# A change to a kernel

A Trainium2 kernel in raw Bass. Each change is traced through the code before it is run; then its result is given, and at the end why.

## The inputs

From the reference program:

~~~python
kernel_name = 'mk_flamingo_gated_d4_seqx_r4_61c94e'
~~~

The reference program's inputs, by name, type and shape:

~~~text
x: float32 [2, 1024, 256]
ctx_1024: float32 [2, 154, 256]
mask_BxS2_bk0: bool [2, 154]
g_xattn: float32 [4]
g_ffn: float32 [4]
L0_xattn_w_q: float32 [256, 256]
L0_xattn_w_k: float32 [256, 256]
L0_xattn_w_v: float32 [256, 256]
L0_ffn_Wr: float32 [256, 8]
L0_ffn_W1: float32 [8, 256, 1024]
L0_ffn_b1: float32 [8, 1024]
L0_ffn_W2: float32 [8, 1024, 256]
L0_ffn_b2: float32 [8, 256]
L1_xattn_ln_x_g: float32 [256]
L1_xattn_ln_x_b: float32 [256]
L1_xattn_ln_l_g: float32 [256]
L1_xattn_ln_l_b: float32 [256]
L1_xattn_q_gamma: float32 [64]
L1_xattn_k_gamma: float32 [64]
L1_xattn_W_q: float32 [256, 256]
L1_xattn_W_kv: float32 [256, 512]
L1_xattn_W_out: float32 [256, 256]
L1_xattn_b_out: float32 [256]
L1_ffn_W1: float32 [8, 256, 512]
L1_ffn_b1: float32 [8, 512]
L1_ffn_W3: float32 [8, 256, 512]
L1_ffn_b3: float32 [8, 512]
L1_ffn_W2: float32 [8, 512, 256]
L1_ffn_b2: float32 [8, 256]
L1_ffn_Wg: float32 [256, 8]
L1_ffn_bg: float32 [8]
L1_ffn_Wf: float32 [256, 256]
L1_ffn_bf: float32 [256]
L2_xattn_w_sim: float32 [768]
L2_xattn_b_sim: float32 [1]
L2_xattn_W_qv: float32 [1024, 256]
L2_xattn_b_qv: float32 [256]
L2_ffn_gate_w: float32 [8, 256]
L2_ffn_gate_b: float32 [8]
L2_ffn_rms_w: float32 [8]
L2_ffn_w1: float32 [8, 256, 512]
L2_ffn_b1: float32 [8, 512]
L2_ffn_w2: float32 [8, 512, 256]
L2_ffn_b2: float32 [8, 256]
L3_xattn_ln_g: float32 [256]
L3_xattn_ln_b: float32 [256]
L3_xattn_Wq: float32 [256, 1024]
L3_xattn_Wkv: float32 [256, 2048]
L3_xattn_Wm: float32 [256, 1024]
L3_xattn_Wo: float32 [1024, 256]
L3_xattn_bo: float32 [256]
L3_ffn_wg: float32 [32, 256]
L3_ffn_w1: float32 [32, 256, 256]
L3_ffn_w2: float32 [32, 256, 256]
L3_ffn_w3: float32 [32, 256, 256]
L3_ffn_sw1: float32 [256, 256]
L3_ffn_sw2: float32 [256, 256]
L3_ffn_sw3: float32 [256, 256]
~~~

## The kernel

This version passes the check below. Parts that the changes do not touch are left out, as marked.

~~~python
from contextlib import ExitStack, contextmanager
import concourse.bass as bass
from concourse import mybir
F32 = mybir.dt.float32
F32R = mybir.dt.float32r
I32 = mybir.dt.int32
U32 = mybir.dt.uint32
ALU = mybir.AluOpType
ACT = mybir.ActivationFunctionType
AX = mybir.AxisListType
P = 128
BATCH, SEQ, D = 2, 1024, 256
TOKENS = BATCH * SEQ
TILES = TOKENS // P
BATCH_TILES = SEQ // P
DC = D // P
CTX = 154
CTX_FIRST = 78
CHUNKS = ((0, CTX_FIRST), (CTX_FIRST, CTX - CTX_FIRST))
# ... lines 20 to 22 left out
    def __init__(self, engine, sem, first=0):
        self.engine, self.sem, self.first, self.n = engine, sem, first, 0
# ... lines 25 to 47 left out
def row_statistics(dve, chip, sem, first, source, twice=False):
# ... lines 49 to 55 left out
def aggregate(dve, sem, first, stats, mean, inv_std, small, twice=False):
# ... lines 57 to 62 left out
    step = Steps(dve, sem, first + 3)
# ... lines 64 to 80 left out
def turn_act(act, chip, s, psum, scale=None, bias=None):
# ... lines 82 to 94 left out
        self.staged, self.turned, self.turned_read = sem(f"{stage}_staged"), sem(f"{stage}_turned"), sem(f"{stage}_turned_read")
def scope(nc, stack, stage, clear=True):
    def sb(name, shape, dtype=F32):
        return stack.enter_context(nc.sbuf_tensor(f"{stage}_{name}", shape, dtype))
# ... lines 99 to 101 left out
    def sem(name):
        semaphores.append(nc.alloc_semaphore(name=f"{stage}_{name}"))
        return semaphores[-1]
# ... lines 105 to 113 left out
        sb, _, _ = scope(nc, stack, "chip", clear=False)
# ... lines 115 to 124 left out
        self.xn = sb("xn", [P, TILES, D])
        self.before = sb("before", [P, P])
        self.ident = sb("ident", [P, P])
        self.ones = sb("ones", [P, P])
        self.gates = sb("gates", [P, 8])
# ... lines 130 to 133 left out
        sb, psum, sem = scope(nc, stack, "setup")
        turned = psum("turned", [P, 4, 512])
        loaded, made, ident_made, ctx_turned, ctx_kept, tanh_done = (
            sem(n) for n in ("loaded", "made", "ident_made", "ctx_turned", "ctx_kept", "tanh_done"))
# ... lines 138 to 179 left out
        sb, psum, sem = scope(nc, stack, "l0a")
# ... lines 181 to 183 left out
        values = sb("values", [P, BATCH, 2, D])
# ... lines 185 to 187 left out
        neg_max, total, factor = sb("neg_max", [P, 2]), sb("total", [P, 2]), sb("factor", [P, 2])
# ... lines 189 to 194 left out
        values_done, values_kept, norm_steps, staged, turned, xt_kept = (sem(n) for n in (
            "values_done", "values_kept", "norm_steps", "staged", "turned", "xt_kept"))
        scored, maxed, exped, probs_turned, probs_kept, out_done, dve_steps = (sem(n) for n in (
            "scored", "maxed", "exped", "probs_turned", "probs_kept", "out_done", "dve_steps"))
# ... lines 199 to 240 left out
            def run(i, more):
                for u in range(BATCH):
                    pe.wait_ge(xt_kept, i * 2 + (u + 1))
                    for c in range(DC):
                        ins = pe.matmul(pb[:, u, 0:CTX], xt[:, u, c, :], keys[:, c, u * CTX:(u + 1) * CTX],
                                        start=c == 0, stop=c == DC - 1)
                    ins.then_inc(scored, 1)
                if more:
                    turn(i + 1)
                for u in range(BATCH):
                    pe.wait_ge(exped, i * 2 + (u + 1))
                    for c, (row, rows) in enumerate(CHUNKS):
                        ins = pe.transpose(pc[0:rows, u, c * P:(c + 1) * P], probs[:, u, row:row + rows], chip.ident[:])
                    ins.then_inc(probs_turned, 1)
                for u in range(BATCH):
                    pe.wait_ge(probs_kept, i * 4 + (2 * u + 2))
                    for c, (row, rows) in enumerate(CHUNKS):
                        ins = pe.matmul(pd[:, u, 0:D], probs_t[0:rows, u, c, :], values[0:rows, u, c, :],
                                        start=c == 0, stop=c == 1)
                    ins.then_inc(out_done, 1)
# ... lines 261 to 272 left out
            def run(i, more):
                for u in range(BATCH):
                    act.wait_ge(maxed, i * 2 + (u + 1))
                    act.activation(probs[:, u, :], pb[:, u, 0:CTX], ACT.Exp, bias=neg_max[:, u:u + 1],
                                   accum_out=total[:, u:u + 1]).then_inc(exped, 1)
                if more:
                    keep(i + 1)
# ... lines 280 to 295 left out
            def run(i, more):
                for u in range(BATCH):
                    dve.wait_ge(scored, i * 2 + (u + 1))
                    dve.tensor_reduce(neg_max[:, u:u + 1], pb[:, u, 0:CTX], AX.X, ALU.max, negate=True).then_inc(maxed, 1)
                if more:
                    normalize(i + 1)
                for u in range(BATCH):
                    dve.wait_ge(probs_turned, i * 2 + (u + 1))
                    for c, (row, rows) in enumerate(CHUNKS):
                        dve.tensor_copy(probs_t[0:rows, u, c, :], pc[0:rows, u, c * P:(c + 1) * P]).then_inc(probs_kept, 1)
                for u in range(BATCH):
                    t = i + u * BATCH_TILES
                    step = Steps(dve, dve_steps, i * 6 + 3 * u)
                    step(dve.reciprocal(factor[:, u:u + 1], total[:, u:u + 1]))
                    step(dve.tensor_scalar(factor[:, u:u + 1], factor[:, u:u + 1], chip.gates[:, 0:1], None, ALU.mult))
                    dve.wait_ge(out_done, i * 2 + (u + 1))
                    step(dve.scalar_tensor_tensor(tile_of(chip.x, t), pd[:, u, 0:D], factor[:, u:u + 1], tile_of(chip.x, t),
                                                  ALU.mult, ALU.add))
            normalize(0)
            steps(dve, run)
def spread(ap, n):
    return ap.unsqueeze(2).to_broadcast([ap.shape[0], ap.shape[1], n])
def choose(dve, step, scores, onehot, order, value, best, drop):
    n = scores.shape[2]
    step(dve.tensor_reduce(value, scores, AX.X, ALU.max))
    step(dve.tensor_tensor(onehot, scores, spread(value, n), ALU.is_equal))
    step(dve.tensor_tensor(onehot, onehot, order, ALU.mult))
    step(dve.tensor_reduce(best, onehot, AX.X, ALU.max))
    step(dve.tensor_tensor(onehot, onehot, spread(best, n), ALU.is_equal))
    if drop:
        step(dve.scalar_tensor_tensor(scores, onehot, -drop, scores, ALU.mult, ALU.add))
# ... lines 327 to 340 left out
    experts = tiles.shape[1]
# ... lines 342 to 348 left out
def routing_constants(pool, sem, order, restart, thresholds, ascending):
    experts = order.shape[2]
    step = 1 if ascending else -1
    pool.iota(order, [[0, TILES], [step, experts]], base=1 if ascending else experts, channel_multiplier=0,
              allow_small_or_imprecise_dtypes=True).then_inc(sem, 1)
    if thresholds is not None:
        pool.iota(thresholds, [[0, experts], [P, TILES]], base=0, channel_multiplier=0,
                  allow_small_or_imprecise_dtypes=True).then_inc(sem, 1)
    pool.iota(restart, [[0, experts], [1, TILES]], base=0, channel_multiplier=0,
              allow_small_or_imprecise_dtypes=True).then_inc(sem, 1)
# ... lines 359 to 362 left out
        yield engine.snap(g, min_val=1, max_val=max_tiles)
# ... lines 364 to 368 left out
TABLE_CHUNK = 8
def table_constants(pool, sem, lanes, columns, ids):
    iota = dict(allow_small_or_imprecise_dtypes=True)
    pool.iota(lanes, [[1, P]], base=0, channel_multiplier=0).then_inc(sem, 1)
    pool.iota(columns, [[1, columns.shape[1]]], base=0, channel_multiplier=0).then_inc(sem, 1)
    pool.iota(ids, [[0, ids.shape[1] // TILES], [P, TILES]], base=-TOKENS, channel_multiplier=1, **iota).then_inc(sem, 1)
def show_slots(dve, step, sem, place, slot, lane, column, lanes, columns, ids, at_column, of_token, at_lane):
    entries, width = place.shape[1], columns.shape[1]
# ... lines 377 to 384 left out
def invert_slots(pe, out, at_lane, values, ready=None):
# ... lines 386 to 389 left out
        ins = pe.matmul(out, at_lane[:, n, :], values[:, n, :], start=n == 0, stop=n == entries - 1)
    return ins
def token_table(dve, step, sums, own, spare, table):
    step(dve.scalar_tensor_tensor(spare, sums, 0.0, own.to_broadcast([P, sums.shape[1]]), ALU.is_equal, ALU.mult))
    step(dve.scalar_tensor_tensor(table, sums, float(TOKENS), spare, ALU.add, ALU.add))
def l0_ffn(nc, chip, I):
    E, F = 8, 1024
    FC = F // P
# ... lines 398 to 400 left out
    SLOT_TILES = MAX_TILES + 3
    rows = nc.dram_tensor("l0f_rows", [TOKENS + P, D], F32, kind="Internal").ap()
    sums = nc.dram_tensor("l0f_sums", [TOKENS + P, D], F32, kind="Internal").ap()
    with ExitStack() as stack:
        sb, psum, sem = scope(nc, stack, "l0f")
# ... lines 406 to 410 left out
        logits, exps, chosen, product = (sb(n, [P, TILES, E]) for n in ("logits", "exps", "chosen", "product"))
        order = sb("order", [P, TILES, E])
        restart, thresholds, rank, upto, compare = (sb(n, [P, E, TILES]) for n in ("restart", "thresholds", "rank", "upto", "compare"))
        best, weight, place = (sb(n, [P, TILES]) for n in ("best", "weight", "place"))
        tiles, ends = sb("tiles", [P, E]), sb("ends", [P, E])
        tile_counts, all_tiles = sb("tile_counts", [P, E], I32), sb("all_tiles", [P, 1], I32)
        slot, lane, column_of = (sb(n, [P, TILES], I32) for n in ("slot", "lane", "column_of"))
        lanes, columns, ids, own = sb("lanes", [P, P], I32), sb("columns", [P, SLOT_TILES], I32), sb("ids", [P, TILES]), sb("own", [P, 1])
        at_column, of_token = sb("at_column", [P, TILES, SLOT_TILES]), sb("of_token", [P, TILES, SLOT_TILES], F32R)
        at_lane = sb("at_lane", [P, TILES, P], F32R)
        spare, table = sb("spare", [P, SLOT_TILES]), sb("table", [P, SLOT_TILES], I32)
        in_index, out_index = sb("in_index", [P, 1], I32), sb("out_index", [P, 1], I32)
# ... lines 423 to 426 left out
        p_xt = psum("p_xt", [P, 512])
        p_hidden = psum("p_hidden", [P, HB, 512])
        p_y = psum("p_y", [P, 512])
        turn = TurnSemaphores(sem, "t")
# ... lines 431 to 435 left out
        all_stored, indexed, taken = sem("all_stored"), sem("indexed"), sem("taken")
# ... lines 437 to 607 left out
def l1_ffn(nc, chip, I):
    E, F, K = 8, 512, 2
    FC = F // P
    MAX_TILES = K * TILES + E - 1
    SLOT_TILES = MAX_TILES + 3
    ENTRIES = K * TILES
    rows = nc.dram_tensor("l1f_rows", [TOKENS + P, D], F32, kind="Internal").ap()
    outs = nc.dram_tensor("l1f_outs", [K * TOKENS + P, D], F32, kind="Internal").ap()
    with ExitStack() as stack:
        sb, psum, sem = scope(nc, stack, "l1f")
# ... lines 618 to 622 left out
        logits, exps, chosen = (sb(n, [P, TILES, E]) for n in ("logits", "exps", "chosen"))
        picked, product = sb("picked", [P, K, TILES, E]), sb("product", [P, K, TILES, E])
        order = sb("order", [P, TILES, E])
        restart, thresholds, rank, upto, compare = (sb(n, [P, E, TILES]) for n in ("restart", "thresholds", "rank", "upto", "compare"))
        best, total = sb("best", [P, TILES]), sb("total", [P, TILES])
        place, weight = sb("place", [P, ENTRIES]), sb("weight", [P, K, TILES])
        tiles, ends = sb("tiles", [P, E]), sb("ends", [P, E])
        tile_counts, all_tiles = sb("tile_counts", [P, E], I32), sb("all_tiles", [P, 1], I32)
        slot, lane, column_of = (sb(n, [P, ENTRIES], I32) for n in ("slot", "lane", "column_of"))
        lanes, columns, ids, own = sb("lanes", [P, P], I32), sb("columns", [P, SLOT_TILES], I32), sb("ids", [P, ENTRIES]), sb("own", [P, 1])
        at_column, of_token = sb("at_column", [P, ENTRIES, SLOT_TILES]), sb("of_token", [P, ENTRIES, SLOT_TILES], F32R)
# ... lines 634 to 906 left out
def l2_attention(nc, chip, I):
    with ExitStack() as stack:
# ... lines 909 to 918 left out
        tile_min, batch_min, shift, sums, inv_sums = sb("tile_min", [P, 2]), sb("batch_min", [1, 2]), sb("shift", [P, 2]), sb("sums", [P, 2]), sb("inv_sums", [P, 2])
# ... lines 920 to 1163 left out
def l2_ffn(nc, chip, I):
    E, F = 8, 512
# ... lines 1166 to 1168 left out
    with ExitStack() as stack:
# ... lines 1170 to 1177 left out
        best, root, weight, other = (sb(n, [P, TILES]) for n in ("best", "root", "weight", "other"))
# ... lines 1179 to 1181 left out
        p_h, p_y, p_s = psum("p_h", [P, FC, 512]), psum("p_y", [P, 2, 512]), psum("p_s", [P, 2, 512])
# ... lines 1183 to 1220 left out
        def _(pe):
# ... lines 1222 to 1235 left out
            def run(i, more):
                first = more
                def make_hidden(n):
# ... lines 1239 to 1245 left out
                    for f in range(FC):
                        pe.wait_ge(h_kept, at * FC + (f + 1))
                        for c in range(DC):
                            columns = slice(c * F + f * P, c * F + (f + 1) * P)
# ... lines 1250 to 1298 left out
        def _(dve):
# ... lines 1300 to 1336 left out
            def run(i, more):
                for n in range(2 * BLOCKS):
                    at = i * (2 * BLOCKS) + n
                    for f in range(FC):
                        dve.wait_ge(h_kept, at * FC + (f + 1 + FC))
                        dve.tensor_tensor(hidden_lo[:, n % 2, f, :], hidden[:, f, :], hidden_hi[:, n % 2, f, :].bitcast(F32),
                                          ALU.subtract).then_inc(lo_made, 1)
                    if n >= 1:
                        add_up(i, n - 1)
                    if n == 1:
                        split_weights(i * 2 + 1, 1)
                    if n == BLOCKS + 1 and more:
                        split_weights(i * 2 + 2, 0)
                add_up(i, 2 * BLOCKS - 1)
# ... lines 1351 to 1401 left out
class Attention:
# ... lines 1403 to 1444 left out
    def uses_before(self, unit):
        first, each = len(self.first_order), len(self.order)
# ... lines 1447 to 1450 left out
    def last(self, unit):
# ... lines 1452 to 1538 left out
def attention_pe(pe, chip, a, unit, u, uses, project, mask=None, following=True):
    slots = side_slots(bool(a.parts))
# ... lines 1541 to 1546 left out
    def multiply_values(unit, u, n):
# ... lines 1548 to 1555 left out
        slot = n % a.pt_slots
# ... lines 1557 to 1592 left out
def attention_act(act, a, unit, u, uses, scale, project, mask=None, following=True):
    slots = side_slots(bool(a.parts))
# ... lines 1595 to 1620 left out
def keep_part_act(act, a, uses, name, unit, u):
# ... lines 1622 to 1633 left out
    to, columns = (a.q1 if name[0] == "q" else a.k1), part_columns(name)
# ... lines 1635 to 1637 left out
def keep_part_dve(dve, a, uses, name, unit, u):
# ... lines 1639 to 1657 left out
    columns = part_columns(name)
# ... lines 1659 to 1670 left out
def largest(dve, a, unit, n):
# ... lines 1672 to 1674 left out
def attention_dve(dve, chip, a, unit, u, uses, project, following=True):
    slots = side_slots(bool(a.parts))
    for n in range(SLOTS_OF_UNIT):
# ... lines 1678 to 1693 left out
        if a.split:
            slot, rows = n % a.pt_slots, key_chunk(n % 10)[1]
# ... lines 1696 to 1748 left out
def double_parts(sp, a, unit, u):
    for j, name in enumerate(Q_PARTS):
        sp.wait_ge(a.hi_kept, unit * 10 + 2 * (j + 1))
        columns = part_columns(name)
# ... lines 1753 to 1789 left out
def l1_attention(nc, chip, I):
    PAIRS = 2
    INNER = 2 * HEAD * PAIRS
    HEADS = 2 * PAIRS
    CT = 2 * BATCH
    SCALE = HEAD ** -0.5
    OFF = 1e30
    with ExitStack() as kept_stack:
# ... lines 1798 to 1806 left out
        with ExitStack() as stack:
            sb, psum, sem = scope(nc, stack, "l1p")
            w = sb("w", [P, DC, 3 * INNER])
            rows_in, columns = sb("rows_in", [10, P]), sb("columns", [P, 10])
# ... lines 1811 to 1815 left out
            sums, inv, half, value = (sb(n, [P, TILES + CT, 2 * HEADS]) for n in ("sums", "inv", "half", "value"))
# ... lines 1817 to 1853 left out
            def _(pe):
# ... lines 1855 to 1877 left out
                def project_tile(n):
# ... lines 1879 to 1883 left out
                    if t < TILES:
                        source, at, first = chip.xt, t * P, 0
                    else:
                        source, at, first = ctxn_t, (t - TILES) // 2 * CTX + CHUNKS[t % 2][0], INNER
# ... lines 1888 to 1910 left out
            def _(act):
# ... lines 1912 to 1927 left out
                def keep_tile(n):
                    t, bank = in_order[n], n % 2
                    rows, first = tile_rows(t), 0 if t < TILES else INNER
# ... lines 1931 to 1956 left out
            def _(dve):
# ... lines 1958 to 1960 left out
                dve.tensor_scalar(gb[:], gb[:], chip.gates[:, 1:2], None, ALU.mult).then_inc(gb_made, 1)
# ... lines 1962 to 1971 left out
                for k in range(CT):
                    rows = tile_rows(TILES + k)
                    dve.tensor_scalar(c_stage[0:rows, k, :], chip.ctx[0:rows, k // 2, k % 2, :], c_mean[0:rows, k:k + 1],
                                      c_inv[0:rows, k:k + 1], ALU.subtract, ALU.mult).then_inc(c_staged, 1)
                def add_squares(n):
                    t = in_order[n]
                    rows, first = tile_rows(t), 0 if t < TILES else INNER
# ... lines 1979 to 1988 left out
                def scale_tile(n):
                    t = in_order[n]
                    rows, first = tile_rows(t), 0 if t < TILES else INNER
                    dve.wait_ge(qk_kept, n + 1)
                    part = qk[0:rows, t, first:2 * INNER].rearrange("p (h d) -> p h d", d=HEAD)
                    dve.tensor_tensor(part, part, spread(inv[0:rows, n, first // HEAD:2 * HEADS], HEAD), ALU.mult).then_inc(scaled, 1)
# ... lines 1995 to 2003 left out
        with ExitStack() as stack:
            sb, psum, sem = scope(nc, stack, "l1a2")
            a = Attention(sb, psum, sem, projected=False, gate=chip.gates[:, 1:2],
# ... lines 2007 to 2010 left out
            def source_of(name, pair, b):
                columns = part_columns(name)
# ... lines 2013 to 2029 left out
            def keep_lo_dve(dve, unit, u, n):
# ... lines 2031 to 2034 left out
                for h in range(2):
                    hi, other = head_rows(h)
                    columns = part_columns(name)
# ... lines 2038 to 2048 left out
            def _(pe):
# ... lines 2050 to 2054 left out
                last = BATCH * PAIRS - 1
# ... lines 2056 to 2087 left out
def l3_attention(nc, chip, I):
    PAIRS = 8
    INNER = 2 * HEAD * PAIRS
    SCALE = HEAD ** -0.5
    with ExitStack() as stack:
# ... lines 2093 to 2097 left out
        a = Attention(sb, psum, sem, projected=True, gate=chip.gates[:, 3:4], split=True)
        turn = TurnSemaphores(sem, "t")
        loaded, norm_steps, gb_made, ln_turned, ln_kept, w_loaded, wo_loaded = (sem(n) for n in (
            "loaded", "norm_steps", "gb_made", "ln_turned", "ln_kept", "w_loaded", "wo_loaded"))
        block = stack.enter_context(nc.Block())
        def load_weights(sp, pair):
            for k, (name, at) in enumerate((("L3_xattn_Wq", 0), ("L3_xattn_Wkv", 0), ("L3_xattn_Wkv", INNER), ("L3_xattn_Wm", 0))):
                sp.dma_start(w[:, k, :, :], I[name].rearrange("(c p) n -> p c n", p=P)[:, :, bass.ds(pair * P + at, P)]).then_inc(w_loaded, 16)
        def load_w_out(sp, pair):
            sp.dma_start(wo[:], I["L3_xattn_Wo"][bass.ds(pair * P, P), :]).then_inc(wo_loaded, 16)
        def project_pe(pe, bank, name, unit, u):
            if name == "q0" and u == 0:
                first = isinstance(unit, int) and unit == 0
                pe.wait_ge(w_loaded, 64 if first else unit * 32 + 96)
            base = u * SEQ
# ... lines 2113 to 2165 left out
        def _(pe):
# ... lines 2167 to 2175 left out
            last = BATCH * PAIRS - 1
# ... lines 2177 to 2190 left out
        def _(dve):
# ... lines 2192 to 2200 left out
            attention_units(dve, PAIRS, lambda unit, u, following: attention_dve(
                dve, chip, a, unit, u, (a.cycle if following else a.last)(unit), project, following=following))
# ... lines 2203 to 2208 left out
            add_bias_pool(pool, chip, turn, gb_made, gb[:])
            pool.wait_ge(gb_made, 1 + BIAS_STEPS)
            pool.wait_ge(a.prepared, a.prepares)
            pool.sem_inc(a.spread_done, 1)
            pool.sem_inc(a.ot_done, 2)
            attention_units(pool, PAIRS, lambda unit, u, following: attention_pool(pool, a, unit, u))
            attention_end(None, None, pool, a, BATCH * PAIRS - 1)
def l3_ffn(nc, chip, I, out):
    E, F, K = 32, 256, 4
# ... lines 2218 to 2259 stand in the diff
        block = stack.enter_context(nc.Block())
# ... lines 2261 to 2273 stand in the diff
                    run(i * 2 + u, u, i, True)
            for u in range(2):
                run(E - 2 + u, u, E // 2 - 1, False)
        @block.sync
        def _(sp):
            sp.dma_start(wg_rows[:], I["L3_ffn_wg"]).then_inc(loaded, 16)
# ... lines 2280 to 2302 stand in the diff
            sp.wait_ge(summed, 48 * E)
            for b in range(BATCH):
                sp.dma_start(out[b], sums[b * SEQ:(b + 1) * SEQ, :]).then_inc(copied, 16)
            sp.wait_ge(copied, 16 * BATCH)
        @block.gpsimd
        def _(pool):
            pool.sem_inc(y_free, 2)
# ... lines 2310 to 2347 stand in the diff
            for c in range(DC):
                ins = pe.transpose(p_y[:, 0, c * E:(c + 1) * E], wg_rows[:, c * P:(c + 1) * P], chip.ident[0:E, 0:E])
            ins.then_inc(wg_turned, 1)
            for t in range(TILES):
                pe.wait_ge(turn.staged, t + 1)
                if t >= TURN_BANKS:
                    pe.wait_ge(turn.turned_read, t + 1 - TURN_BANKS)
                for c in range(DC):
                    ins = pe.transpose(p_h[:, t % TURN_BANKS, c * P:(c + 1) * P], x_ext[:, t, c * P:(c + 1) * P], chip.ident[:])
                ins.then_inc(turn.turned, 1)
            pe.wait_ge(wg_kept, 1)
            for t in range(TILES):
                pe.wait_ge(turn.turned_read, t + 1)
                for c in range(DC):
# ... lines 2362 to 2393 stand in the diff
                        ins = pe.transpose(p_xt[:, c, at:at + n], x_rows[0:n, u, j, c * P:(c + 1) * P], chip.ident[0:n, 0:n])
                ins.then_inc(x_turned, 1)
            def run(e, u, i, more):
                pe.wait_ge(w_loaded[u], i * 48 + 48)
                pe.wait_ge(xt_kept, e * DC + (DC + 1))
                pe.wait_ge(h_kept, e * FC + 1)
                for f in range(FC):
                    for k, w in ((0, w1), (2, w3)):
                        for c in range(DC):
                            ins = pe.matmul(p_h[:, k + f, 0:CAP], w[:, u, c, f * P:(f + 1) * P], xt[:, u, c, :],
                                            start=c == 0, stop=c == DC - 1)
                    ins.then_inc(h_done, 1)
                if more or u == 0:
                    turn_rows(e + 1, 1 - u, i + u)
                pe.wait_ge(y_kept, e * 3 + 1)
                for f, j in ((0, 0), (0, 2), (1, 0), (1, 2), (0, 1), (1, 1)):
                    at, n = PIECES[j]
                    pe.wait_ge(h_kept, e * FC + (f + 2))
                    ins = pe.matmul(p_y[0:n, j // 2, j % 2 * D:j % 2 * D + D], hidden[:, f, at:at + n], w2[:, u, f, :],
                                    start=f == 0, stop=f == FC - 1)
                    if f == FC - 1:
                        ins.then_inc(y_done, 1)
            pe.wait_ge(z_added, TILES)
            pe.sem_inc(y_done, 1)
            turn_rows(0, 0, 0)
            experts(pe, run)
        @block.scalar
        def _(act):
            turn_act(act, chip, turn, p_h)
            act.wait_ge(route_steps, 2)
# ... lines 2424 to 2435 stand in the diff
                    act.wait_ge(h_kept, e * FC + 1)
                    act.activation(silu[:, f, :], p_h[:, f, 0:CAP], ACT.Silu).then_inc(silu_kept, 1)
            experts(act, run)
        @block.vector
        def _(dve):
            row_statistics(dve, chip, norm_steps, 0, chip.x)
            dve.wait_ge(wg_turned, 1)
            dve.tensor_copy(wg[:], p_y[:, 0, 0:DC * E].rearrange("p (c e) -> p c e", c=DC)).then_inc(wg_kept, 1)
            for t in range(TILES):
                dve.tensor_scalar(x_ext[:, t, 0:D], chip.x[:, t, :], chip.mean[:, t:t + 1], chip.inv_std[:, t:t + 1],
                                  ALU.subtract, ALU.mult).then_inc(turn.staged, 1)
            dve.wait_ge(routed, 1)
            step = Steps(dve, route_steps)
            p_logits = p_y[:, 1, :].rearrange("p (t e) -> p t e", e=E)
            step(dve.tensor_reduce(best[:], p_logits, AX.X, ALU.max))
            step(dve.tensor_tensor(scores[:], p_logits, spread(best[:], E), ALU.subtract))
            dve.wait_ge(exped, 1)
            step(dve.tensor_reduce(total[:], scores[:], AX.X, ALU.add))
# ... lines 2454 to 2474 stand in the diff
            dve.sem_inc(weighed, 1)
            dve.wait_ge(ranked, 1)
            within, tile_total = (p_y[:, n, :].rearrange("p (e t) -> p e t", e=E) for n in range(2))
            ranks_dve(dve, step, rank[:], upto[:], within, tile_total, restart[:])
# ... lines 2479 to 2505 stand in the diff
                    dve.tensor_copy(xt[:, u, c, :], p_xt[:, c, 0:CAP]).then_inc(xt_kept, 1)
            def keep_meta(e, u, free):
                dve.wait_ge(x_turned, e + 1)
                dve.wait_ge(y_free, free)
                rows = PIECES[2][1]
                of_expert = bass.ds(e + WEIGHTS_AT, 1)
                dve.tensor_copy(token_index[:, u, 0:2], x_rows[:, u, 0:2, TOKEN_AT])
# ... lines 2513 to 2518 stand in the diff
                    dve.wait_ge(y_done, e * 3 + 1)
                    dve.tensor_tensor(hidden[:, f, :], silu[:, f, :], p_h[:, 2 + f, 0:CAP], ALU.mult).then_inc(h_kept, 1)
                if more or u == 0:
                    keep_xt(e + 1, 1 - u)
                dve.wait_ge(y_free, e + 1)
                dve.wait_ge(y_done, e * 3 + 3)
                rows = PIECES[2][1]
                dve.wait_ge(meta_kept, e + 1)
                dve.tensor_scalar(y_rows[0:rows, u, 2, :], p_y[0:rows, 1, 0:D], row_weight[0:rows, u, 2:3], None, ALU.mult).then_inc(y_kept, 1)
                dve.wait_ge(y_done, e * 3 + 4)
                for j in range(2):
                    dve.tensor_scalar(y_rows[:, u, j, :], p_y[:, 0, j * D:(j + 1) * D], row_weight[:, u, j:j + 1], None, ALU.mult
# ... lines 2531 to 2536 stand in the diff
            keep_meta(0, 0, 1)
            experts(dve, run)
def build(nc, I, out):
    with ExitStack() as stack:
        chip = Chip(nc, stack)
        setup(nc, chip, I)
        l0_attention(nc, chip, I)
        l0_ffn(nc, chip, I)
        l1_attention(nc, chip, I)
# ... lines 2546 to 2564 left out
~~~

## The check

Each version is built for the chip and then run in the instruction-level simulator with its race detector on. The run must end, and the outputs must be finite and agree with the reference within bounds. A version can fail by a data race, a semaphore race, a deadlock, NaN or inf, wrong values, a read of memory that it has not written, or a refusal by the build. The simulator fills memory that was never written with NaN and refuses most reads of bytes that still belong to an earlier tile.

## Change 1, to the kernel above

~~~diff
--- before.py
+++ after.py
@@ -2218,42 +2218,51 @@
     G, KEPT_GROUPS = 8, 4
     FC = F // P
     CAP = TOKENS * K * 5 // (E * 4)
-    SLOTS_USED = E * CAP
     PIECES = ((0, P), (P, P), (2 * P, CAP - 2 * P))
+    PIECE_COLUMNS = len(PIECES)
+    TABLE = E * PIECE_COLUMNS
+    ENTRIES = TILES * K
+    COLUMN_CHUNK = 16
     FAR = 65536.0
+    TAKEN, NEVER = -4.0, -9.0
     TOKEN_AT, WEIGHTS_AT, ROW = D, D + 4, D + 4 + E
-    CLEAR = 8
-    CLEARS = SLOTS_USED // (P * CLEAR)
-    slots_x = nc.dram_tensor("l3f_slots_x", [SLOTS_USED + K * TOKENS, ROW], F32, kind="Internal").ap()
-    sums = nc.dram_tensor("l3f_sums", [TOKENS + P * CLEAR, D], F32, kind="Internal").ap()
+    rows = nc.dram_tensor("l3f_rows", [TOKENS + P, ROW], F32, kind="Internal").ap()
+    sums = nc.dram_tensor("l3f_sums", [TOKENS + P, D], F32, kind="Internal").ap()
     with ExitStack() as stack:
         sb, psum, sem = scope(nc, stack, "l3f")
         wg_rows, wg = sb("wg_rows", [E, D]), sb("wg", [P, DC, E])
         sw1, sw3, sw2 = sb("sw1", [P, DC, F]), sb("sw3", [P, DC, F]), sb("sw2", [P, FC, D])
         w1, w3, w2 = sb("w1", [P, 2, DC, F]), sb("w3", [P, 2, DC, F]), sb("w2", [P, 2, FC, D])
-        empty = sb("empty", [P, CLEAR, ROW])
+        empty = sb("empty", [P, ROW])
         x_ext = sb("x_ext", [P, TILES, ROW])
         probs = sb("probs", [P, TILES, E])
-        scores, chosen, product = (sb(n, [P, TILES, E]) for n in ("scores", "chosen", "product"))
-        picked = [sb(f"picked{k}", [P, TILES, E]) for k in range(K)]
-        groups, group_pick, group_kept, group_order = (sb(n, [P, TILES, G]) for n in ("groups", "group_pick", "group_kept", "group_order"))
-        order = sb("order", [P, TILES, E])
+        scores, chosen = sb("scores", [P, TILES, E]), sb("chosen", [P, TILES, E])
+        open_scores, left_scores = sb("open_scores", [P, TILES, E + K]), sb("left_scores", [P, TILES, E + K])
+        groups, left_groups = sb("groups", [P, TILES, G + K]), sb("left_groups", [P, TILES, G + K])
+        largest_groups, largest_scores, places = (sb(n, [P, TILES, 8]) for n in ("largest_groups", "largest_scores", "places"))
+        closed = sb("closed", [P, TILES, G])
         restart, bases, rank, upto = (sb(n, [P, E, TILES]) for n in ("restart", "bases", "rank", "upto"))
         best, total = sb("best", [P, TILES]), sb("total", [P, TILES])
-        weight, place, fits, spare = (sb(n, [P, K, TILES]) for n in ("weight", "place", "fits", "spare"))
-        scatter_index = sb("scatter_index", [P, K, TILES], I32)
+        slot, lane, column_of = (sb(n, [P, TILES, K], I32) for n in ("slot", "lane", "column_of"))
+        lanes, columns, ids, own = sb("lanes", [P, P], I32), sb("columns", [P, TABLE], I32), sb("ids", [P, TILES]), sb("own", [P, 1])
+        of_token = sb("of_token", [P, ENTRIES, TABLE], F32R)
+        at_lane = sb("at_lane", [P, ENTRIES, P], F32R)
+        spare, table = sb("spare", [P, TABLE]), sb("table", [P, TABLE + 2 * PIECE_COLUMNS], I32)
+        in_index = sb("in_index", [P, 2, PIECE_COLUMNS], I32)
         token_index, row_weight = sb("token_index", [P, 2, 3], I32), sb("row_weight", [P, 2, 3])
-        z_silu, z_hidden = sb("z_silu", [P, FC, 512]), sb("z_hidden", [P, FC, 512])
+        z_silu, z_hidden = (chip.xn[:, n:n + 4, :].rearrange("p (f a) d -> p f (a d)", f=FC) for n in (0, 4))
         x_rows, xt = sb("x_rows", [P, 2, 3, ROW]), sb("xt", [P, 2, DC, CAP])
         silu, hidden, y_rows = sb("silu", [P, FC, CAP]), sb("hidden", [P, FC, CAP]), sb("y_rows", [P, 2, 3, D])
         p_xt, p_h, p_y = psum("p_xt", [P, DC, 512]), psum("p_h", [P, 4, 512]), psum("p_y", [P, 2, 512])
         turn = TurnSemaphores(sem, "t")
-        (loaded, s_loaded, zeroed, cleared, constants, norm_steps, wg_turned, wg_kept, routed, exped, chose, ranked, route_steps,
-         placed, scattered, z_done, z_silu_kept, z_kept, z_out, z_added, x_turned, xt_kept, h_done, silu_kept, h_kept, y_done,
-         y_kept, y_free, summed, based, copied, meta_kept, weighed, probs_kept, taken) = (sem(n) for n in (
-            "loaded", "s_loaded", "zeroed", "cleared", "constants", "norm_steps", "wg_turned", "wg_kept", "routed", "exped", "chose",
-            "ranked", "route_steps", "placed", "scattered", "z_done", "z_silu_kept", "z_kept", "z_out", "z_added", "x_turned",
-            "xt_kept", "h_done", "silu_kept", "h_kept", "y_done", "y_kept", "y_free", "summed", "based", "copied", "meta_kept",
+        (loaded, s_loaded, zeroed, constants, norm_steps, wg_turned, wg_kept, routed, exped, chose, ranked,
+         route_steps, rows_kept, columns_shown, tokens_shown, lanes_shown, inverted, tabled, indexed, z_done,
+         z_silu_kept, z_kept, z_out, z_added, x_turned, xt_kept, h_done, silu_kept, h_kept, y_done, y_kept, y_free,
+         summed, based, copied, meta_kept, weighed, probs_kept, taken) = (sem(n) for n in (
+            "loaded", "s_loaded", "zeroed", "constants", "norm_steps", "wg_turned", "wg_kept", "routed", "exped",
+            "chose", "ranked", "route_steps", "rows_kept", "columns_shown", "tokens_shown", "lanes_shown", "inverted",
+            "tabled", "indexed", "z_done", "z_silu_kept", "z_kept", "z_out", "z_added", "x_turned", "xt_kept",
+            "h_done", "silu_kept", "h_kept", "y_done", "y_kept", "y_free", "summed", "based", "copied", "meta_kept",
             "weighed", "probs_kept", "taken"))
         w_loaded = [sem("w_loaded0"), sem("w_loaded1")]
         x_loaded = [sem("x_loaded0"), sem("x_loaded1")]
@@ -2261,13 +2270,6 @@
         def load_expert(sp, e, u):
             for w, name, inner in ((w1, "L3_ffn_w1", DC), (w3, "L3_ffn_w3", DC), (w2, "L3_ffn_w2", FC)):
                 sp.dma_start(w[:, u, :, :], expert(I[name], e).rearrange("(c p) f -> p c f", p=P)).then_inc(w_loaded[u], 16)
-        def slot_rows(slots, rows, e, u):
-            last, n = PIECES[2]
-            return ((slots[bass.ds(e * CAP, 2 * P), :].rearrange("(t p) d -> p t d", p=P), rows[:, u, 0:2, :]),
-                    (slots[bass.ds(e * CAP + last, n), :], rows[0:n, u, 2, :]))
-        def load_rows(sp, e, u):
-            for dram, rows in slot_rows(slots_x, x_rows, e, u):
-                sp.dma_start(rows, dram).then_inc(x_loaded[u], 16)
         def experts(engine, run):
             with engine.Fori(0, E // 2 - 1) as i:
                 for u in range(2):
@@ -2280,23 +2282,20 @@
             for w, name in ((sw1, "L3_ffn_sw1"), (sw3, "L3_ffn_sw3"), (sw2, "L3_ffn_sw2")):
                 sp.dma_start(w[:], I[name].rearrange("(c p) f -> p c f", p=P)).then_inc(s_loaded, 16)
             sp.wait_ge(zeroed, 2)
-            for n in range(CLEARS):
-                rows = slots_x[n * P * CLEAR:(n + 1) * P * CLEAR, :].rearrange("(p n) d -> p (n d)", p=P)
-                sp.dma_start(rows, empty[:].rearrange("p n d -> p (n d)")).then_inc(cleared, 16)
-            sp.dma_start(sums[TOKENS:TOKENS + P * CLEAR, :].rearrange("(p n) d -> p n d", p=P), empty[:, :, 0:D]).then_inc(based, 16)
+            sp.dma_start(rows[TOKENS:TOKENS + P, :], empty[:]).then_inc(rows_kept, 16)
+            sp.dma_start(sums[TOKENS:TOKENS + P, :], empty[:, 0:D]).then_inc(based, 16)
             for u in range(2):
                 load_expert(sp, u, u)
-            sp.wait_ge(placed, K)
-            sp.wait_ge(scattered, 16 * K * TILES)
-            for u in range(2):
-                load_rows(sp, u, u)
+            sp.wait_ge(turn.staged, TILES)
+            sp.wait_ge(weighed, 3)
+            sp.wait_ge(constants, 8)
+            for q in range(4):
+                sp.dma_start(rows[4 * q * P:4 * (q + 1) * P, :].rearrange("(t p) d -> p t d", p=P), x_ext[:, 4 * q:4 * (q + 1), :]
+                             ).then_inc(rows_kept, 16)
             sp.wait_ge(z_added, TILES)
             sp.dma_start(sums[0:TOKENS, :].rearrange("(t p) d -> p t d", p=P), chip.x[:]).then_inc(based, 16)
             def run(e, u, i, more):
                 if more:
-                    sp.wait_ge(x_turned, e + 1)
-                    sp.wait_ge(meta_kept, e + 1)
-                    load_rows(sp, e + 2, u)
                     sp.wait_ge(y_done, e * 3 + 4)
                     load_expert(sp, e + 2, u)
             experts(sp, run)
@@ -2310,38 +2309,50 @@
             iota = dict(allow_small_or_imprecise_dtypes=True)
             pool.memset(empty[:], 0.0).then_inc(zeroed, 1)
             pool.wait_ge(zeroed, 1)
-            pool.iota(empty[:, :, TOKEN_AT], [[1, CLEAR]], base=TOKENS, channel_multiplier=CLEAR, **iota).then_inc(zeroed, 1)
-            routing_constants(pool, constants, order[:], restart[:], None, ascending=False)
-            pool.iota(group_order[:], [[0, TILES], [-1, G]], base=G, channel_multiplier=0, **iota).then_inc(constants, 1)
-            pool.iota(bases[:], [[CAP, E], [0, TILES]], base=0, channel_multiplier=0, **iota).then_inc(constants, 1)
-            pool.iota(spare[:], [[TOKENS, K], [P, TILES]], base=SLOTS_USED, channel_multiplier=1, **iota).then_inc(constants, 1)
+            pool.iota(empty[:, TOKEN_AT:TOKEN_AT + 1], [[0, 1]], base=TOKENS, channel_multiplier=1, **iota).then_inc(zeroed, 1)
+            pool.iota(restart[:], [[0, E], [1, TILES]], base=0, channel_multiplier=0, **iota).then_inc(constants, 1)
+            pool.iota(bases[:], [[PIECE_COLUMNS * P, E], [0, TILES]], base=1, channel_multiplier=0, **iota).then_inc(constants, 1)
+            table_constants(pool, constants, lanes[:], columns[:], ids[:])
+            pool.iota(own[:], [[0, 1]], base=0, channel_multiplier=1, **iota).then_inc(constants, 1)
             pool.memset(x_ext[:, :, TOKEN_AT:WEIGHTS_AT], 0.0).then_inc(constants, 1)
-            pool.wait_ge(constants, 6)
+            pool.wait_ge(constants, 7)
             pool.iota(x_ext[:, :, TOKEN_AT], [[P, TILES]], base=0, channel_multiplier=1, **iota).then_inc(constants, 1)
+            pool.memset(groups[:, :, G:G + K], NEVER).then_inc(constants, 1)
+            pool.memset(open_scores[:, :, E:E + K], NEVER).then_inc(constants, 1)
             pool.wait_ge(weighed, 1)
             pool.tensor_tensor(probs[:], probs[:], chosen[:], ALU.mult).then_inc(weighed, 1)
             pool.wait_ge(weighed, 2)
             pool.tensor_tensor(x_ext[:, :, WEIGHTS_AT:ROW], probs[:], spread(total[:], E), ALU.mult).then_inc(weighed, 1)
-            pool.wait_ge(weighed, 3)
-            pool.wait_ge(constants, 7)
-            pool.wait_ge(turn.staged, TILES)
-            pool.wait_ge(cleared, 16 * CLEARS)
-            for k in range(K):
-                pool.wait_ge(placed, k + 1)
-                for t in range(TILES):
-                    pool.indirect_dma_start(slots_x, bass.IndirectOffsetOnAxis(scatter_index[:, k, t:t + 1], 0), x_ext[:, t, :], None
-                                            ).then_inc(scattered, 16)
+            def fetch(u):
+                for j, (at, n) in enumerate(PIECES):
+                    pool.indirect_dma_start(x_rows[0:n, u, j, :], None, rows, bass.IndirectOffsetOnAxis(in_index[0:n, u, j:j + 1], 0)
+                                            ).then_inc(x_loaded[u], 16)
+            pool.wait_ge(rows_kept, 80)
+            pool.wait_ge(tabled, 1)
+            for u in range(2):
+                fetch(u)
             pool.wait_ge(based, 32)
-            def run(e, u, i, more):
+            def run(e, u, more, first=False):
+                if more:
+                    pool.wait_ge(indexed, e + 1)
+                    pool.sem_inc(taken, 1)
+                    fetch(u)
+                if not first:
+                    pool.wait_ge(summed, e * 48)
+                    pool.sem_inc(y_free, 1)
                 pool.wait_ge(meta_kept, e + 1)
                 pool.wait_ge(y_kept, e * 3 + 4)
                 pool.sem_inc(taken, 1)
                 for j, (at, n) in enumerate(PIECES):
                     pool.indirect_dma_start(sums, bass.IndirectOffsetOnAxis(token_index[0:n, u, j:j + 1], 0), y_rows[0:n, u, j, :], None,
                                             compute_op=ALU.add).then_inc(summed, 16)
-                pool.wait_ge(summed, e * 48 + 48)
-                pool.sem_inc(y_free, 1)
-            experts(pool, run)
+            run(0, 0, True, first=True)
+            run(1, 1, True)
+            with pool.Fori(1, E // 2 - 1) as i:
+                for u in range(2):
+                    run(i * 2 + u, u, True)
+            for u in range(2):
+                run(E - 2 + u, u, False)
         @block.tensor
         def _(pe):
             pe.wait_ge(loaded, 16)
@@ -2362,32 +2373,47 @@
                     ins = pe.matmul(p_y[:, 1, t * E:(t + 1) * E], chip.xt[:, c, t * P:(t + 1) * P], wg[:, c, :],
                                     start=c == 0, stop=c == DC - 1)
             ins.then_inc(routed, 1)
-            def shared_block(b):
-                pe.wait_ge(z_kept, b * FC)
+            def shared_hidden(b):
+                if b >= 1:
+                    pe.wait_ge(z_kept, b * FC)
                 for f in range(FC):
                     for k, w in ((0, sw1), (2, sw3)):
                         for c in range(DC):
                             ins = pe.matmul(p_h[:, k + f, :], w[:, c, f * P:(f + 1) * P], chip.xt[:, c, b * 512:(b + 1) * 512],
                                             start=c == 0, stop=c == DC - 1)
                     ins.then_inc(z_done, 1)
+            def shared_out(b):
+                pe.wait_ge(z_kept, (b + 1) * FC)
                 for t in range(4):
                     at = 4 * b + t
-                    pe.wait_ge(z_kept, (b + 1) * FC)
                     if at >= 2:
                         pe.wait_ge(z_added, at - 1)
                     for f in range(FC):
                         ins = pe.matmul(p_xt[:, t % 2, 0:D], z_hidden[:, f, t * P:(t + 1) * P], sw2[:, f, :],
                                         start=f == 0, stop=f == FC - 1)
                     ins.then_inc(z_out, 1)
+            pe.wait_ge(s_loaded, 48)
+            shared_hidden(0)
+            shared_out(0)
             pe.wait_ge(chose, 1)
             rhs = chosen[:].rearrange("p t e -> p e t")
             pe.matmul(p_y[:, 0, :].rearrange("p (e t) -> p e t", e=E), chip.before[:], rhs, start=True, stop=True)
             pe.matmul(p_y[:, 1, :].rearrange("p (e t) -> p e t", e=E), chip.ones[:], rhs, start=True, stop=True).then_inc(ranked, 1)
-            pe.wait_ge(s_loaded, 48)
-            for b in range(4):
-                shared_block(b)
+            shared_hidden(1)
+            shared_out(1)
+            shared_hidden(2)
+            for n in range(ENTRIES):
+                if n % TABLE_CHUNK == 0:
+                    pe.wait_ge(lanes_shown, n // TABLE_CHUNK + 1)
+                if n % COLUMN_CHUNK == 0:
+                    pe.wait_ge(tokens_shown, (n + COLUMN_CHUNK) // K)
+                ins = pe.matmul(p_y[:, 0, 0:TABLE], at_lane[:, n, :], of_token[:, n, :], start=n == 0, stop=n == ENTRIES - 1)
+            ins.then_inc(inverted, 1)
+            shared_out(2)
+            shared_hidden(3)
+            shared_out(3)
             def turn_rows(e, u, i):
-                pe.wait_ge(x_loaded[u], i * 32 + 32)
+                pe.wait_ge(x_loaded[u], i * 48 + 48)
                 pe.wait_ge(xt_kept, e * DC + 1)
                 for c in range(DC):
                     for j, (at, n) in enumerate(PIECES):
@@ -2424,12 +2450,21 @@
             act.activation(scores[:], scores[:], ACT.Exp).then_inc(exped, 1)
             act.wait_ge(route_steps, 5)
             act.copy(probs[:], scores[:]).then_inc(probs_kept, 1)
-            for b in range(4):
+            def shared_silu(b):
                 for f in range(FC):
                     act.wait_ge(z_done, b * FC + f + 1)
                     if b >= 1:
                         act.wait_ge(z_kept, (b - 1) * FC + f + 1)
                     act.activation(z_silu[:, f, :], p_h[:, f, :], ACT.Silu).then_inc(z_silu_kept, 1)
+            shared_silu(0)
+            shared_silu(1)
+            for t in range(TILES):
+                if t % (COLUMN_CHUNK // K) == 0:
+                    act.wait_ge(columns_shown, t // (COLUMN_CHUNK // K) + 1)
+                one_tile = of_token[:, t * K:(t + 1) * K, :]
+                act.mul(one_tile, one_tile.bitcast(F32), ids[:, t:t + 1]).then_inc(tokens_shown, 1)
+            shared_silu(2)
+            shared_silu(3)
             def run(e, u, i, more):
                 for f in range(FC):
                     act.wait_ge(h_done, e * FC + (f + 1))
@@ -2454,21 +2489,38 @@
             step(dve.reciprocal(total[:], total[:]))
             step(dve.tensor_tensor(scores[:], scores[:], spread(total[:], E), ALU.mult))
             dve.wait_ge(probs_kept, 1)
-            dve.wait_ge(constants, 5)
+            dve.wait_ge(constants, 10)
             step(dve.tensor_scalar(restart[:], restart[:], 0.0, None, ALU.is_gt))
-            step(dve.tensor_reduce(groups[:].rearrange("p t g -> p (t g)"), scores[:].rearrange("p t (g n) -> p (t g) n", g=G), AX.X, ALU.max))
-            for k in range(KEPT_GROUPS):
-                choose(dve, step, groups[:], group_pick[:], group_order[:], total[:], best[:], 2.0)
-            step(dve.tensor_scalar(group_kept[:], groups[:], 0.0, 2.0, ALU.is_ge, ALU.mult))
-            step(dve.tensor_tensor(scores[:].rearrange("p t (g n) -> p (t g) n", g=G), scores[:].rearrange("p t (g n) -> p (t g) n", g=G),
-                                   spread(group_kept[:].rearrange("p t g -> p (t g)"), E // G), ALU.subtract))
-            for k in range(K):
-                choose(dve, step, scores[:], picked[k][:], order[:], weight[:, k, :], best[:], 2.0)
-            step(dve.tensor_tensor(chosen[:], picked[0][:], picked[1][:], ALU.add))
-            for k in range(2, K):
-                step(dve.tensor_tensor(chosen[:], chosen[:], picked[k][:], ALU.add))
+            def take_largest(largest, values, width, left):
+                for t in range(TILES):
+                    ins = dve.max(largest[:, t, :], values[:, t, 0:width])
+                step(ins)
+                step(dve.memset(largest[:, :, K:8], NEVER))
+                for t in range(TILES):
+                    ins = dve.match_replace(left[:, t, :], largest[:, t, :], values[:, t, :], TAKEN)
+                step(ins)
+            def shared_mult(b):
+                for f in range(FC):
+                    dve.wait_ge(z_silu_kept, b * FC + f + 1)
+                    if b >= 1:
+                        dve.wait_ge(z_out, 4 * b)
+                    dve.tensor_tensor(z_hidden[:, f, :], z_silu[:, f, :], p_h[:, 2 + f, :], ALU.mult).then_inc(z_kept, 1)
+            def shared_add(b):
+                for t in range(4 * b, 4 * b + 4):
+                    dve.wait_ge(z_out, t + 1)
+                    dve.scalar_tensor_tensor(chip.x[:, t, :], p_xt[:, t % 2, 0:D], chip.gates[:, 7:8], chip.x[:, t, :],
+                                             ALU.mult, ALU.add).then_inc(z_added, 1)
+            step(dve.tensor_reduce(groups[:, :, 0:G], scores[:].rearrange("p t (g n) -> p t g n", g=G), AX.X, ALU.max))
+            take_largest(largest_groups, groups, G, left_groups)
+            step(dve.tensor_scalar(closed[:], left_groups[:, :, 0:G], 0.0, 2.0, ALU.is_ge, ALU.mult))
+            step(dve.tensor_tensor(open_scores[:, :, 0:E].rearrange("p t (g n) -> p t g n", g=G), scores[:].rearrange("p t (g n) -> p t g n", g=G),
+                                   closed[:].unsqueeze(3).to_broadcast([P, TILES, G, E // G]), ALU.subtract))
+            shared_mult(0)
+            take_largest(largest_scores, open_scores, E, left_scores)
+            shared_add(0)
+            step(dve.tensor_scalar(chosen[:], left_scores[:, :, 0:E], TAKEN, None, ALU.is_le))
             dve.sem_inc(chose, 1)
-            step(dve.tensor_reduce(total[:], weight[:].rearrange("p k t -> p t k"), AX.X, ALU.add))
+            step(dve.tensor_reduce(total[:], largest_scores[:, :, 0:K], AX.X, ALU.add))
             step(dve.tensor_scalar(total[:], total[:], 1e-9, None, ALU.add))
             step(dve.reciprocal(total[:], total[:]))
             step(dve.tensor_scalar(total[:], total[:], chip.gates[:, 7:8], None, ALU.mult))
@@ -2479,27 +2531,31 @@
             step(dve.tensor_scalar(upto[:], rank[:], float(CAP), FAR, ALU.is_ge, ALU.mult))
             step(dve.tensor_tensor(rank[:], rank[:], upto[:], ALU.add))
             step(dve.tensor_tensor(rank[:], rank[:], bases[:], ALU.add))
-            for k in range(K):
-                slot, inside = place[:, k, :], fits[:, k, :]
-                step(dve.tensor_tensor(product[:], picked[k][:], rank[:].rearrange("p e t -> p t e"), ALU.mult))
-                step(dve.tensor_reduce(slot, product[:], AX.X, ALU.add))
-                step(dve.tensor_scalar(inside, slot, FAR, None, ALU.is_lt))
-                step(dve.tensor_tensor(slot, slot, inside, ALU.mult))
-                step(dve.tensor_scalar(inside, inside, -1.0, 1.0, ALU.mult, ALU.add))
-                step(dve.tensor_tensor(inside, inside, spare[:, k, :], ALU.mult))
-                step(dve.tensor_tensor(slot, slot, inside, ALU.add))
-                step(dve.tensor_copy(scatter_index[:, k, :], slot))
-                dve.sem_inc(placed, 1)
-            for b in range(4):
-                for f in range(FC):
-                    dve.wait_ge(z_silu_kept, b * FC + f + 1)
-                    if b >= 1:
-                        dve.wait_ge(z_out, 4 * b)
-                    dve.tensor_tensor(z_hidden[:, f, :], z_silu[:, f, :], p_h[:, 2 + f, :], ALU.mult).then_inc(z_kept, 1)
-                for t in range(4 * b, 4 * b + 4):
-                    dve.wait_ge(z_out, t + 1)
-                    dve.scalar_tensor_tensor(chip.x[:, t, :], p_xt[:, t % 2, 0:D], chip.gates[:, 7:8], chip.x[:, t, :],
-                                             ALU.mult, ALU.add).then_inc(z_added, 1)
+            step(dve.tensor_tensor(scores[:], chosen[:], rank[:].rearrange("p e t -> p t e"), ALU.mult))
+            for t in range(TILES):
+                ins = dve.max(places[:, t, :], scores[:, t, :])
+            step(ins)
+            step(dve.tensor_scalar(slot[:], places[:, :, 0:K], -1.0, None, ALU.add))
+            step(dve.tensor_scalar(lane[:], slot[:], P - 1, None, ALU.bitwise_and))
+            step(dve.tensor_scalar(column_of[:], slot[:], 7, None, ALU.logical_shift_right))
+            shared_mult(1)
+            flat_lane, flat_column = lane[:].rearrange("p t k -> p (t k)"), column_of[:].rearrange("p t k -> p (t k)")
+            for n in range(0, ENTRIES, COLUMN_CHUNK):
+                dve.tensor_tensor(of_token[:, n:n + COLUMN_CHUNK, :], spread(flat_column[:, n:n + COLUMN_CHUNK], TABLE),
+                                  columns[:].unsqueeze(1).to_broadcast([P, COLUMN_CHUNK, TABLE]), ALU.is_equal).then_inc(columns_shown, 1)
+                for m in range(n, n + COLUMN_CHUNK, TABLE_CHUNK):
+                    dve.tensor_tensor(at_lane[:, m:m + TABLE_CHUNK, :], spread(flat_lane[:, m:m + TABLE_CHUNK], P),
+                                      lanes[:].unsqueeze(1).to_broadcast([P, TABLE_CHUNK, P]), ALU.is_equal).then_inc(lanes_shown, 1)
+                if n == COLUMN_CHUNK:
+                    shared_add(1)
+            shared_mult(2)
+            dve.wait_ge(inverted, 1)
+            token_table(dve, step, p_y[:, 0, 0:TABLE], own[:], spare[:], table[:, 0:TABLE])
+            step(dve.tensor_copy(in_index[:].rearrange("p u j -> p (u j)"), table[:, 0:2 * PIECE_COLUMNS]))
+            dve.sem_inc(tabled, 1)
+            shared_add(2)
+            shared_mult(3)
+            shared_add(3)
             def keep_xt(e, u):
                 dve.wait_ge(x_turned, e + 1)
                 for c in range(DC):
@@ -2513,6 +2569,7 @@
                 dve.tensor_copy(token_index[0:rows, u, 2:3], x_rows[0:rows, u, 2, TOKEN_AT:TOKEN_AT + 1])
                 dve.tensor_copy(row_weight[:, u, 0:2], x_rows[:, u, 0:2, of_expert].rearrange("p j a -> p (j a)"))
                 dve.tensor_copy(row_weight[0:rows, u, 2:3], x_rows[0:rows, u, 2, of_expert]).then_inc(meta_kept, 1)
+                dve.tensor_copy(in_index[:, u, :], table[:, bass.ds((e + 2) * PIECE_COLUMNS, PIECE_COLUMNS)]).then_inc(indexed, 1)
             def run(e, u, i, more):
                 for f in range(FC):
                     dve.wait_ge(silu_kept, e * FC + (f + 1))
@@ -2531,6 +2588,7 @@
                                       ).then_inc(y_kept, 1)
                 if more or u == 0:
                     keep_meta(e + 1, 1 - u, e + 2)
+            step(dve.memset(table[:, TABLE:], TOKENS))
             for counted in (xt_kept, h_kept, y_kept):
                 dve.sem_inc(counted, 1)
             keep_xt(0, 0)
~~~

### Trace

**1. Hunks in order.**
- Declarations: `slots_x` becomes `rows` [2176, 292]; `sums` shrinks to 2176 rows; `picked`, `order` and others go. `open_scores`, `left_scores`, `of_token`, `at_lane`, `table`, `in_index` arrive. `z_silu`, `z_hidden` become views of `chip.xn`.
- `slot_rows`, `load_rows` go.
- SP: writes `rows` (`rows_kept`), no slot loads.
- Pool: new constants, `fetch` gathers, scatter wait moved.
- PE: shared blocks split and interleaved with rank and inversion matmuls on `p_y`.
- ACT: `shared_silu`, `act.mul` on `of_token`.
- DVE: `max`/`match_replace` choice, table building, shared steps interleaved.
- DVE `keep_meta`: `in_index` copy, `indexed`; memset of the table tail.

**2. Sizes.** CAP = 2048·4·5/128 = 320, so the pieces are 128, 128, 64; TABLE = 96, ENTRIES = 64. `of_token` takes 24576 B and `at_lane` 32768 B per partition. Removed buffers give back about 32 KB, so growth is about 36 KB. The printed l3f buffers sum to about 142 KiB. The Chip lines are partly left out; the three [P,16,256]-sized arrays and small ones suggest about 55 KB more, under the 208 KiB of the SBUF page of the Trainium skill. The exact total cannot be formed.

**3. Does the choice pick four groups and four experts?** `dve.max(largest[:, t, :], values[:, t, 0:width])` has widths 8 and 32. Entries 4..7 then become -9. `match_replace` runs over 12 or 36 columns, whose last four are -9 from Pool, so the -9s match only padding. Taken groups become -4, and `closed` is 2 for the other four. Open scores stay at least 0, closed ones lie in [-2, -1], and `ALU.is_le` against -4 marks exactly four. The pads are ordered by `dve.wait_ge(constants, 10)`. Only the last `max` of each loop carries an increment; VectorE is strict FIFO, and `step(ins)` waits before the memset.

**4. Constants count.** restart 1, bases 2, lanes/columns/ids 5, own 6, x_ext memset 7, wait 7, token iota 8, groups 9, open_scores 10. DVE waits 10, SP waits 8. ACT reads `ids` only after `columns_shown`, behind the DVE wait. All three agree.

**5. Slots.** `bases` is 384e + 1, ranks count from 0 as the old base shows, and the top four of `chosen * rank` are the chosen ones (at least 1, others 0). `-1.0` restores the slot; lane is slot & 127 and column is 3e + (rank >> 7). Overflow adds 65536, giving a column of at least 512, which matches none of 96. Weights sum `largest_scores[:, :, 0:K]`, untouched by the memset of K:8. Values hold.

**6. Inversion.** The PE waits for `tokens_shown` are 4, 8, 12, 16 at n = 0, 16, 32, 48; ACT gives 16. `lanes_shown` reaches 8, and the last wait is n = 56 → 8. Both operands are written as F32R, and ids have magnitude at most 2048. `p_y` bank 0 held `within`; `ranks_dve` finishes before the DVE tables that release PE. Afterwards `token_table` reads bank 0 behind `inverted`, and expert outputs wait for `z_added` 16, later on DVE. No bank pair overlaps.

**7. Can the interleaving deadlock?** PE: hidden0, out0, chose, rank, hidden1, out1, hidden2, invert, out2, hidden3, out3. DVE: mult0, choice, add0, chose, ranks, mult1, chunks 0 and 16, add1, chunks 32 and 48, mult2, inverted, add2, mult3, add3.
- out0 at tile 2 waits `z_added` 1; add0 needs only `z_out` 1, before `chose`.
- out1 at tile 6 waits `z_added` 5; add1 follows two chunks that wait for nothing from PE.
- mult2 needs silu2, behind ACT's token loop, which needs `columns_shown` 4, already made by DVE.
- Invert needs all tokens, then `inverted` frees DVE; out2 needs `z_kept` 6 from mult2, and hidden3 the same.

The chain completes.

**8. Shared buffers.** hidden0 overwrites `p_h`, used by the turns; the logits loop waited for `turned_read` 16. Silu of block b waits for `z_kept` of b-1; mult waits `z_out` 4b. `z_silu`, a view of `chip.xn`, is written by ACT before being read by DVE, and PE reads `z_hidden` behind `z_kept`. The printed l3_ffn reads `chip.x` and `chip.xt`; lines inside `row_statistics` are left out, but that runs far earlier on DVE.

**9. `rows` and first gathers.** SP increments `rows_kept` 16 + 4·16 = 80, after `staged` 16, `weighed` 3 and `constants` 8, which cover all columns of `x_ext`. Pool waits the full 80. `table` runs from 0 to 2175: real tokens, or 2048 + p for an empty slot, inside 2176 rows. `empty` carries token 2048 + p and zero weights.

**10. Expert loop.** `x_loaded` 48 per fetch; PE waits `i * 48 + 48`. Expert 0: `keep_meta(0)` waits `x_turned` 1, so the gather has landed, then loads `in_index[:, 0]` from columns 6..8, `indexed` 1. Pool run(0) fetches expert 2 and scatters 0. Run(1): `indexed` 2, fetch 3, `summed` 48, `y_free` 3. DVE's `keep_meta(2)` waits `y_free` 3. Middle e = 10: `summed` 480, `y_free` 12, which `keep_meta(11)` needs. Pool's e = 29 fetches 31; 30 and 31 do not fetch. `keep_meta(31)` reads columns 99..101 of 102, set by the memset. Because `indexed` follows the metadata copies on DVE and `x_turned` covers PE, the overwrite of `x_rows` is ordered.

**11. Do the three scatters of one expert meet?** Formerly an empty slot's token was `TOKENS + 8p + n`, unique among 320 consecutive slots. Now it is 2048 + lane, so piece 1 and piece 2 share a spare row when an expert has fewer than 192 tokens, and nothing orders the three accumulates. The DMA page of the Trainium skill says such an accumulate can be lost. Here each addend is a zero-weighted zero row, and `out` reads only `sums[0:2048]`, so values survive. A detector working by actual rows could flag it; the loads depend on data not printed (mean 256). A detector working by the whole tensor would already have flagged the three unordered scatters of the passing version.

**12. Operand rules.** The `closed` subtraction has three free dims per operand, within the 3-D tensor_tensor layout. Token-table operations read one PSUM input each. Pool touches no PSUM.

**13. Forecast.** Values, counts and waits close. The riskiest new access is the `x_rows`/`in_index` refill, closed by `pool.wait_ge(indexed, e + 1)`. What remains is the possible spare-row collision of step 11, then space. A pass is expected; a data race is the likeliest failure.

Verdict before the run: it passes the check (chance of passing: 69 in 100).

### Result

The version failed with a data race.

~~~text
RaceCondition: Single-core race (core 0)
READ(l3f_sums) without proper synchronization with prior op WRITE(l3f_sums) that updates l3f_summed to 16, but this READ only waited on l3f_summed >= 0 since its last clear or decrement (32 increments before that are not counted). Both are SDMA packets (numbered per (queue, engine) ring, over the whole run, in the order their producers registered them): prior is packet #127 on SWDGE queue 0 (qPoolDynamic) engine 12; current is packet #128 on SWDGE queue 0 (qPoolDynamic) engine 12: same ring (engine 12), but no packet from #127 up to (not including) #128 carries DMB, and a bit on the later pack [cut]
Prior Instruction I-17013 :  PL DMACopy out=[dt.float32@l3f_sums_set:[[256, 2176], [1, 256]]] in=[dt.float32@l3f_y_rows_set:[[1536, 128], [1, 256]], dt.int32@l3f_token_index_set:[[6, 128], [1, 1]], R[Pool_last_index_17011]] queue=qPoolDynamic mode=Copy oob_is_err=True cce_op=AluOpType.add single_packet=False ant_dge_precooked=False  update:S[l3f_summed]+=16
Current Instruction I-17016 :  PL DMACopy out=[dt.float32@l3f_sums_set:[[256, 2176], [1, 256]]] in=[dt.float32@l3f_y_rows_set+256:[[1536, 128], [1, 256]], dt.int32@l3f_token_index_set+1:[[6, 128], [1, 1]], R[Pool_last_index_17014]] queue=qPoolDynamic mode=Copy oob_is_err=True cce_op=AluOpType.add single_packet=False ant_dge_precooked=False  update:S[l3f_summed]+=16
~~~

## Trying a fix

Step 11 found this fault. I-17013 and I-17016 accumulate into `l3f_sums` through `token_index` columns 0 and 1, the first two pieces, with only `l3f_summed` >= 0 waited for. Each piece needs its own 128 spare rows. The message is cut after "later pack".

~~~diff
--- before.py
+++ after.py
@@ -2227,6 +2227,7 @@
     TAKEN, NEVER = -4.0, -9.0
     TOKEN_AT, WEIGHTS_AT, ROW = D, D + 4, D + 4 + E
-    rows = nc.dram_tensor("l3f_rows", [TOKENS + P, ROW], F32, kind="Internal").ap()
-    sums = nc.dram_tensor("l3f_sums", [TOKENS + P, D], F32, kind="Internal").ap()
+    SPARE_END = TOKENS + PIECE_COLUMNS * P
+    rows = nc.dram_tensor("l3f_rows", [SPARE_END, ROW], F32, kind="Internal").ap()
+    sums = nc.dram_tensor("l3f_sums", [SPARE_END, D], F32, kind="Internal").ap()
     with ExitStack() as stack:
         sb, psum, sem = scope(nc, stack, "l3f")
@@ -2234,5 +2235,5 @@
         sw1, sw3, sw2 = sb("sw1", [P, DC, F]), sb("sw3", [P, DC, F]), sb("sw2", [P, FC, D])
         w1, w3, w2 = sb("w1", [P, 2, DC, F]), sb("w3", [P, 2, DC, F]), sb("w2", [P, 2, FC, D])
-        empty = sb("empty", [P, ROW])
+        empty = sb("empty", [P, PIECE_COLUMNS, ROW])
         x_ext = sb("x_ext", [P, TILES, ROW])
         probs = sb("probs", [P, TILES, E])
@@ -2245,5 +2246,5 @@
         best, total = sb("best", [P, TILES]), sb("total", [P, TILES])
         slot, lane, column_of = (sb(n, [P, TILES, K], I32) for n in ("slot", "lane", "column_of"))
-        lanes, columns, ids, own = sb("lanes", [P, P], I32), sb("columns", [P, TABLE], I32), sb("ids", [P, TILES]), sb("own", [P, 1])
+        lanes, columns, ids, own = sb("lanes", [P, P], I32), sb("columns", [P, TABLE], I32), sb("ids", [P, TILES]), sb("own", [P, TABLE])
         of_token = sb("of_token", [P, ENTRIES, TABLE], F32R)
         at_lane = sb("at_lane", [P, ENTRIES, P], F32R)
@@ -2283,6 +2284,6 @@
                 sp.dma_start(w[:], I[name].rearrange("(c p) f -> p c f", p=P)).then_inc(s_loaded, 16)
             sp.wait_ge(zeroed, 2)
-            sp.dma_start(rows[TOKENS:TOKENS + P, :], empty[:]).then_inc(rows_kept, 16)
-            sp.dma_start(sums[TOKENS:TOKENS + P, :], empty[:, 0:D]).then_inc(based, 16)
+            sp.dma_start(rows[TOKENS:SPARE_END, :].rearrange("(t p) d -> p t d", p=P), empty[:]).then_inc(rows_kept, 16)
+            sp.dma_start(sums[TOKENS:SPARE_END, :].rearrange("(t p) d -> p t d", p=P), empty[:, :, 0:D]).then_inc(based, 16)
             for u in range(2):
                 load_expert(sp, u, u)
@@ -2310,9 +2311,9 @@
             pool.memset(empty[:], 0.0).then_inc(zeroed, 1)
             pool.wait_ge(zeroed, 1)
-            pool.iota(empty[:, TOKEN_AT:TOKEN_AT + 1], [[0, 1]], base=TOKENS, channel_multiplier=1, **iota).then_inc(zeroed, 1)
+            pool.iota(empty[:, :, TOKEN_AT], [[P, PIECE_COLUMNS]], base=TOKENS, channel_multiplier=1, **iota).then_inc(zeroed, 1)
             pool.iota(restart[:], [[0, E], [1, TILES]], base=0, channel_multiplier=0, **iota).then_inc(constants, 1)
             pool.iota(bases[:], [[PIECE_COLUMNS * P, E], [0, TILES]], base=1, channel_multiplier=0, **iota).then_inc(constants, 1)
             table_constants(pool, constants, lanes[:], columns[:], ids[:])
-            pool.iota(own[:], [[0, 1]], base=0, channel_multiplier=1, **iota).then_inc(constants, 1)
+            pool.iota(own[:], [[0, E], [P, PIECE_COLUMNS]], base=0, channel_multiplier=1, **iota).then_inc(constants, 1)
             pool.memset(x_ext[:, :, TOKEN_AT:WEIGHTS_AT], 0.0).then_inc(constants, 1)
             pool.wait_ge(constants, 7)
@@ -2551,5 +2552,6 @@
             shared_mult(2)
             dve.wait_ge(inverted, 1)
-            token_table(dve, step, p_y[:, 0, 0:TABLE], own[:], spare[:], table[:, 0:TABLE])
+            step(dve.scalar_tensor_tensor(spare[:], p_y[:, 0, 0:TABLE], 0.0, own[:], ALU.is_equal, ALU.mult))
+            step(dve.scalar_tensor_tensor(table[:, 0:TABLE], p_y[:, 0, 0:TABLE], float(TOKENS), spare[:], ALU.add, ALU.add))
             step(dve.tensor_copy(in_index[:].rearrange("p u j -> p (u j)"), table[:, 0:2 * PIECE_COLUMNS]))
             dve.sem_inc(tabled, 1)
~~~

Empty slots of piece j now name row 2048 + 128j + lane, real tokens of one expert are distinct, and experts are separated by the waits on `summed`. No semaphore count changes. `empty` and `own` add 2716 bytes per partition to a total that cannot be formed exactly, and a later fault may have been hidden. The estimate of step 2 leaves room, so a pass is likelier than not. Chance of passing: 85 in 100.

The patched version passed the check.

The run confirms that different spare rows for the three pieces end the race, and that SBUF holds the 2716 added bytes; it proves no hunk alone, and the patched version was not run on a chip. The patch cures the fault without a new wait: the scatters stay overlapped, and the table and gathers are kept. It gives up 256 more rows in each DRAM tensor. No other printed place shows the slip.

## Why change 1 failed

The DMA page of the Trainium skill gives the rule: an accumulating DMA beside another access of the same bytes must wait for the earlier DMA's semaphore. Before the change, `channel_multiplier=CLEAR` gave any 320 consecutive empty slots different rows. Here only the checker objects: the colliding addends are zero rows with zero weight, and `out` reads only rows below 2048.

The trace in hindsight. Step 11 found the mechanism and then discounted it. It named pieces 1 and 2, which collide below 192 tokens, but left out pieces 0 and 1, the reported pair, which collide below 128.

It left open whether the detector goes by rows or by tensor. Its own observation decides this: the three unordered scatters stand in the passing kernel too, where 1024 spare rows kept them apart. Only a row-wise detector fits that, and the patched version bears it out, since it passes with the scatters still unordered.

Step 11 then leaned on the mean load of 256, which bounds no single expert; one of 32 below 192 was enough. That values survive answers only the value check, and the check lists a data race separately. Step 13 named a data race as the likeliest failure, but called the `x_rows`/`in_index` refill the riskiest access and still forecast a pass. The counts of steps 4, 9 and 10 hold.

To carry over. When a change replaces the padding rows of an accumulating scatter, check that all unordered scatters in flight together still name different rows, empty slots included. When all the colliding addends are zero, the values stay right, but that does not satisfy a race detector.
